# Setup arithmetic on the Pool engine (gate clamp and low parts of the split weights) issued as smaller instructions

A Trainium2 kernel in raw Bass, reviewed for correctness before it was run.

## The reference

~~~python
import numpy as np
import jax
import jax.numpy as jnp
def _softmax(x, axis=-1):
    return jax.nn.softmax(x, axis=axis)
def _gelu(x):
    return jax.nn.gelu(x, approximate=True)
def _silu(x):
    return jax.nn.silu(x)
def _sigmoid(x):
    return jax.nn.sigmoid(x)
def _layernorm(x, axis=-1, eps=1e-05):
    m = jnp.mean(x, axis=axis, keepdims=True)
    v = jnp.var(x, axis=axis, keepdims=True)
    return (x - m) / jnp.sqrt(v + eps)
def _scatter_add(tgt, idx, src, axis=0):
    return tgt.at[idx].add(src)
def _segment_sum(src, seg, n):
    return jax.ops.segment_sum(src, seg, n)
kernel_name = 'mk_adaln_d1_jaxref_r8_40eb2f'
def setup_inputs(seed: int=0):
    np.random.seed(seed)
    _w = jnp.asarray
    def _L0_attn_setup():
        import jax, jax.numpy as jnp
        import numpy as np
        N_Q, N_KV = (16, 4)
        def _rope(x):
            d = x.shape[-1]
            T = x.shape[-2]
            inv_freq = 1.0 / 10000.0 ** (jnp.arange(d // 2, dtype=jnp.float32) * 2.0 / d)
            emb = jnp.arange(T, dtype=jnp.float32)[:, None] * inv_freq[None, :]
            cos, sin = (jnp.cos(emb), jnp.sin(emb))
            x1, x2 = (x[..., 0::2], x[..., 1::2])
            return jnp.concatenate([x1 * cos - x2 * sin, x1 * sin + x2 * cos], axis=-1)
        key = jax.random.key(seed)
        ks = jax.random.split(key, 5)
        B, T, C = (4, 256, 256)
        g = N_Q // N_KV
        Ckv = C // g
        s = 0.02
        return {'x': jax.random.normal(ks[0], (B, T, C), dtype=jnp.float32), 'Wq': jax.random.normal(ks[1], (C, C), dtype=jnp.float32) * s, 'bq': jnp.zeros((C,), dtype=jnp.float32), 'Wk': jax.random.normal(ks[2], (C, Ckv), dtype=jnp.float32) * s, 'bk': jnp.zeros((Ckv,), dtype=jnp.float32), 'Wv': jax.random.normal(ks[3], (C, Ckv), dtype=jnp.float32) * s, 'bv': jnp.zeros((Ckv,), dtype=jnp.float32), 'Wo': jax.random.normal(ks[4], (Ckv, C), dtype=jnp.float32) * s, 'bo': jnp.zeros((C,), dtype=jnp.float32)}
    _L0_attn_in = _L0_attn_setup()
    def _L0_ffn_setup():
        import jax, jax.numpy as jnp
        import numpy as np
        B, T, D, FF = (4, 256, 256, 704)
        EPS = 1e-06
        def rmsnorm(x, w):
            var = jnp.mean(jnp.square(x), axis=-1, keepdims=True)
            return x * jax.lax.rsqrt(var + EPS) * w
        key = jax.random.key(seed)
        ks = jax.random.split(key, 9)
        s = 0.02
        return {'hidden_states': jax.random.normal(ks[0], (B, T, D), jnp.float32), 'w_router': jax.random.normal(ks[1], (D,), jnp.float32) * s, 'b_router': jnp.zeros((), jnp.float32), 'norm1_w': jnp.ones((D,), jnp.float32), 'wv': jax.random.normal(ks[2], (D, D), jnp.float32) * s, 'bv': jnp.zeros((D,), jnp.float32), 'wo': jax.random.normal(ks[3], (D, D), jnp.float32) * s, 'norm2_w': jnp.ones((D,), jnp.float32), 'w_gate': jax.random.normal(ks[4], (D, FF), jnp.float32) * s, 'w_up': jax.random.normal(ks[5], (D, FF), jnp.float32) * s, 'w_down': jax.random.normal(ks[6], (FF, D), jnp.float32) * s}
    _L0_ffn_in = _L0_ffn_setup()
    _L0_c = _w((lambda *s: np.random.randn(*s).astype(np.float32) * 0.05)(4, 256))
    _L0_wmod = _w((lambda *s: np.random.randn(*s).astype(np.float32) * 0.05)(256, 6 * 256) * 256 ** (-0.5))
    _d = {'L0_attn_x': _L0_attn_in['x'], 'L0_attn_Wq': _L0_attn_in['Wq'], 'L0_attn_bq': _L0_attn_in['bq'], 'L0_attn_Wk': _L0_attn_in['Wk'], 'L0_attn_bk': _L0_attn_in['bk'], 'L0_attn_Wv': _L0_attn_in['Wv'], 'L0_attn_bv': _L0_attn_in['bv'], 'L0_attn_Wo': _L0_attn_in['Wo'], 'L0_attn_bo': _L0_attn_in['bo'], 'L0_ffn_w_router': _L0_ffn_in['w_router'], 'L0_ffn_b_router': _L0_ffn_in['b_router'], 'L0_ffn_norm1_w': _L0_ffn_in['norm1_w'], 'L0_ffn_wv': _L0_ffn_in['wv'], 'L0_ffn_bv': _L0_ffn_in['bv'], 'L0_ffn_wo': _L0_ffn_in['wo'], 'L0_ffn_norm2_w': _L0_ffn_in['norm2_w'], 'L0_ffn_w_gate': _L0_ffn_in['w_gate'], 'L0_ffn_w_up': _L0_ffn_in['w_up'], 'L0_ffn_w_down': _L0_ffn_in['w_down'], 'L0_c': _L0_c, 'L0_wmod': _L0_wmod}
    _x0 = _d['L0_attn_x']
    _d['L0_attn_x'] = jax.random.normal(jax.random.fold_in(jax.random.key(seed), 1), (4, 1024, 256), dtype=_x0.dtype)
    del _x0
    return _d
def reference(L0_attn_x, L0_attn_Wq, L0_attn_bq, L0_attn_Wk, L0_attn_bk, L0_attn_Wv, L0_attn_bv, L0_attn_Wo, L0_attn_bo, L0_ffn_w_router, L0_ffn_b_router, L0_ffn_norm1_w, L0_ffn_wv, L0_ffn_bv, L0_ffn_wo, L0_ffn_norm2_w, L0_ffn_w_gate, L0_ffn_w_up, L0_ffn_w_down, L0_c, L0_wmod):
    def _L0_attn_ref(x, Wq, bq, Wk, bk, Wv, bv, Wo, bo):
        import jax, jax.numpy as jnp
        import numpy as np
        N_Q, N_KV = (16, 4)
        def _rope(x):
            d = x.shape[-1]
            T = x.shape[-2]
            inv_freq = 1.0 / 10000.0 ** (jnp.arange(d // 2, dtype=jnp.float32) * 2.0 / d)
            emb = jnp.arange(T, dtype=jnp.float32)[:, None] * inv_freq[None, :]
            cos, sin = (jnp.cos(emb), jnp.sin(emb))
            x1, x2 = (x[..., 0::2], x[..., 1::2])
            return jnp.concatenate([x1 * cos - x2 * sin, x1 * sin + x2 * cos], axis=-1)
        B, T, C = x.shape
        g = N_Q // N_KV
        d = C // N_Q
        q = (x @ Wq + bq).reshape(B, T, N_Q, d).transpose(0, 2, 1, 3)
        k = (x @ Wk + bk).reshape(B, T, N_KV, d).transpose(0, 2, 1, 3)
        v = (x @ Wv + bv).reshape(B, T, N_KV, d).transpose(0, 2, 1, 3)
        q = _rope(q)
        k = _rope(k)
        qg = q.reshape(B, N_KV, g, T, d)
        scores = jnp.einsum('bhgnd,bhsd->bhns', qg, k) * (1.0 / jnp.sqrt(jnp.float32(d)))
        mask = jnp.tril(jnp.ones((T, T), dtype=bool))
        att = jax.nn.softmax(jnp.where(mask, scores, -jnp.inf), axis=-1)
        y = jnp.einsum('bhns,bhsd->bhnd', att, v)
        y = y.transpose(0, 2, 1, 3).reshape(B, T, C // g)
        return y @ Wo + bo
    def _L0_ffn_ref(hidden_states, w_router, b_router, norm1_w, wv, bv, wo, norm2_w, w_gate, w_up, w_down):
        import jax, jax.numpy as jnp
        import numpy as np
        B, T, D, FF = (4, 256, 256, 704)
        EPS = 1e-06
        def rmsnorm(x, w):
            var = jnp.mean(jnp.square(x), axis=-1, keepdims=True)
            return x * jax.lax.rsqrt(var + EPS) * w
        x = hidden_states
        scores = jnp.einsum('btd,d->bt', x, w_router) + b_router
        routed = jax.nn.sigmoid(scores) > 0.5
        h1 = rmsnorm(x, norm1_w)
        v = jnp.einsum('btd,de->bte', h1, wv) + bv
        attn = jnp.einsum('bte,ed->btd', v, wo)
        h = x + attn
        h2 = rmsnorm(h, norm2_w)
        mlp = jnp.einsum('btf,fd->btd', jax.nn.silu(h2 @ w_gate) * (h2 @ w_up), w_down)
        processed = h + mlp
        return jnp.where(routed[..., None], processed, x)
    x = L0_attn_x
    mod = (_silu(L0_c) @ L0_wmod).reshape(L0_c.shape[0], 6, 1, -1)
    sa, ca, ga, sb, cb, gb = (mod[:, 0], mod[:, 1], mod[:, 2], mod[:, 3], mod[:, 4], mod[:, 5])
    ga = (2 * (ga >= 0) - 1) * jnp.maximum(jnp.abs(ga), 0.25)
    gb = (2 * (gb >= 0) - 1) * jnp.maximum(jnp.abs(gb), 0.25)
    h = _layernorm(x, axis=-1) * (1 + ca) + sa
    x = x + ga * _L0_attn_ref(h, L0_attn_Wq, L0_attn_bq, L0_attn_Wk, L0_attn_bk, L0_attn_Wv, L0_attn_bv, L0_attn_Wo, L0_attn_bo)
    h = _layernorm(x, axis=-1) * (1 + cb) + sb
    x = x + gb * _L0_ffn_ref(h, L0_ffn_w_router, L0_ffn_b_router, L0_ffn_norm1_w, L0_ffn_wv, L0_ffn_bv, L0_ffn_wo, L0_ffn_norm2_w, L0_ffn_w_gate, L0_ffn_w_up, L0_ffn_w_down)
    return x
_drawn_inputs = setup_inputs
def setup_inputs(seed=0):
    import zlib
    import numpy as np
    out = dict(_drawn_inputs(seed))
    spreads = {'L0_attn_bq': (0.0, 0.8),
     'L0_attn_bk': (0.0, 0.8),
     'L0_attn_bv': (0.0, 0.8),
     'L0_attn_bo': (0.0, 0.331),
     'L0_ffn_norm1_w': (1.0, 0.6),
     'L0_ffn_bv': (0.0, 0.8),
     'L0_ffn_norm2_w': (1.0, 0.6)}
    factors = {'L0_attn_Wq': 8.0,
     'L0_attn_Wk': 8.0,
     'L0_attn_Wv': 8.0,
     'L0_attn_Wo': 8.0,
     'L0_ffn_w_router': 4.046,
     'L0_ffn_wv': 3.128,
     'L0_ffn_wo': 2.968,
     'L0_ffn_w_gate': 8.0,
     'L0_ffn_w_up': 8.0,
     'L0_ffn_w_down': 8.0}
    for name, (base, spread) in spreads.items():
        noise = np.random.default_rng([zlib.crc32(name.encode()), seed]).standard_normal(out[name].shape)
        drawn = base * np.exp(spread * noise) if base else spread * noise
        out[name] = jnp.asarray(drawn.astype(out[name].dtype))
    for name, factor in factors.items():
        out[name] = (out[name] * factor).astype(out[name].dtype)
    return out
~~~

## The kernel before

This version passed the check below.

Parts that the change does not touch are left out, as marked.

~~~python
from contextlib import ExitStack
import concourse.bass as bass
import numpy as np
from concourse import mybir
F32 = mybir.dt.float32
F32R = mybir.dt.float32r
BF16 = mybir.dt.bfloat16
ALU = mybir.AluOpType
ACT = mybir.ActivationFunctionType
AX = mybir.AxisListType
P = 128
B, T, C = 4, 1024, 256
N_Q, H = 16, 4
G = N_Q // H
D = C // N_Q
HALF = D // 2
FF = 704
KB = C // P
NT = T // P
NJ = NT // 2
CH = 512
NC = T // CH
TPC = CH // P
QKV = 3 * H * D
FB = FF // P
FR = FF - FB * P
NF = FB + 1
GUB = 2 * FB + 1
W1N = C + 2
HR = 64
QK = 3 * D
QKM = QK + 2
WB = H * D + 33
NEG = -1.0e30
LN_EPS, RMS_EPS = 1e-5, 1e-6
V_CSL, V_SETW, V_MODC, V_SETB = 2, 3, 4, 5
M_SETW, M_SETB, M_MOD, M_FWVT, M_W1 = 1, 2, 3, 4, 5
C_IDENT, C_ZERO = 3, 5
NX = 3
WARM, WIDE = 14, CH // (2 * KB * B)
FILL = {('qkv', 0): 6}
HALVES = slice(0, CH // 2), slice(CH // 2, CH)
MAX_UNITS = []
for qt in range(NT):
    for k0 in range(0, (qt + 1) * P, CH):
        kn = min(CH, (qt + 1) * P - k0)
        MAX_UNITS += [(qt, k0, kn, (0, 1))] if 2 * kn <= CH else [(qt, k0, kn, (0,)), (qt, k0, kn, (1,))]
MAX_END = [sum(u[0] < (c + 1) * TPC for u in MAX_UNITS) for c in range(NC)]
P_UNITS = [(c, j, max(0, j - c * TPC) * P) for c in range(NC) for j in range((c + 1) * TPC)]
P_END = [sum(u[0] <= c for u in P_UNITS) for c in range(NC)]
DIAG = [n for n, (c, j, _) in enumerate(P_UNITS) if j >= c * TPC]
NP, ND, NM = len(P_UNITS), len(DIAG), len(MAX_UNITS)
PIECES = 2 * KB
NG = 3
PAIR_T = 2 * P
Z_PAIRS = 3
GROUPS = [(0, 1), (2, 3), (4, 5)]
LO_P = 1
PE_STEPS = dict(xT=NJ, qkv=NJ, stack=NJ, max=NM, mtT=NC, prob=2 * NP, pv=NP, yT=NC, ynT=NC, wo=NJ, hT=NJ,
                a=NT, h2T=NJ, gate=NJ * NG, up=NJ * NG, down=NT)
ACT_STEPS = dict(woh=1, xev=NJ, sthi=NC, stk=NJ, mrow=NC, exp=2 * NP, ycopy=NC, ynev=NC, ms1=NJ, hhi=NJ, ms2=NT, h2=NT, h2hi=NJ,
                 sil=NJ * NG, ffhi=NJ * NG)
DVE_STEPS = dict(wob=1, wol=1, stats=NC, qkvb=NJ, rope=NC, stlo=NC, mxr=NM, mneg=NC, ytm=NC, x1=NJ,
                 norm2=NJ, hlo=NJ, route=NT, h2lo=NJ, fft=NJ * NG, fflo=NJ * (NG - 1), sum=NT)
POOL_STEPS = dict(rstd1=NC, norm1=NT, pmask=ND, rstd2=NJ, rs1=NJ, rs2=NJ, ffl=NJ, fin=NJ)
SP_STEPS = dict(ldx=NC, ldW=1, ldB=1, ldG=1, mrd=NC, store=NJ)
S_STEPS = dict(setw=1, vmodc=1, setb=1, asetw=1, asetb=1, amod=1, afwv=1, aw1=1, pmodc=1, pmod=1, pprep0=1, pprep1=1, aprep=PIECES, awd=1,
               pzero=1, vkeys=1, gmod=1, gw1=1, gprep=PIECES, gwd=1)
COUNT = PE_STEPS | ACT_STEPS | DVE_STEPS | POOL_STEPS | SP_STEPS
SINGLE, PAIR = 1, 2
BANKS = dict(xT=SINGLE, qkv=SINGLE, stack=PAIR, max=PAIR, mtT=SINGLE, prob=PAIR, pv=SINGLE, yT=SINGLE,
             ynT=SINGLE, wo=SINGLE, hT=SINGLE, a=SINGLE, h2T=SINGLE, gate=SINGLE, up=SINGLE, down=SINGLE)
def rows_of(kind, b, n, e):
    return slice(e * HR, (e + 1) * HR) if (kind, b, n) in ON_ROWS else slice(0, P)
def claims(kind, n):
    return kind in BANKS and (kind != "pv" or P_UNITS[n][1] == 0)
# ... lines 77 to 86 left out
ORDER = """
# ... lines 88 to 147 left out
ON_ROWS = set()
# ... lines 149 to 161 left out
STEPS = steps()
# ... lines 163 to 176 left out
BANK, BEFORE = banks_of(STEPS)
def adaln_layer(nc, x, Wq, bq, Wk, bk, Wv, bv, Wo, bo, w_router, b_router, n1, f_wv, f_bv, f_wo, n2,
                w_gate, w_up, w_down, c_in, wmod, rope_cos, rope_sin, out):
    ctx = ExitStack()
    with ctx:
        ctx.enter_context(nc.allow_non_contiguous_dma(reason="short vectors laid over partitions"))
        def sb(name, shape, dt=F32):
            return ctx.enter_context(nc.sbuf_tensor(name, shape, dt))
        def sem(name):
            return ctx.enter_context(nc.semaphore(name))
        mod_dram = nc.dram_tensor("mod_scratch", [B, 4 * C], F32, kind="Internal").ap()
# ... lines 188 to 199 left out
        mrT = wo_mr[P - 32:P - 32 + 2 * H].rearrange("p a c -> p (a c)")
        W1hi = sb("W1hi", [P, KB, W1N], F32R)
        W1lo = sb("W1lo", [P, KB, W1N], F32R)
        b1 = sb("b1", [P, C])
        brout = sb("brout", [P, 1])
        guhi = sb("guhi", [P, KB, GUB, P], F32R)
        gulo = sb("gulo", [P, KB, GUB, P], F32R)
        wdhi = sb("wdhi", [P, NF, C], F32R)
        wdlo = sb("wdlo", [P, NF, C], F32R)
        n1col = sb("n1col", [P, KB])
        n2col = sb("n2col", [P, KB])
# ... lines 211 to 223 left out
        PT = sb("PT", [P, 2, H, CH])
# ... lines 225 to 228 left out
        QKT = sb("QKT", [P, 2 + H, T], F32R)
        V = sb("V", [P, NT, H, 2 * D])
# ... lines 231 to 251 left out
        def placed(name, shape, dt=F32):
            return stretch.enter_context(nc.sbuf_tensor(name, shape, dt))
        with ExitStack() as stretch:
            wg_st = placed("wg_st", [P, KB, FF])
            wu_st = placed("wu_st", [P, KB, FF])
            w1_st = placed("w1_st", [P, KB, W1N])
            fwvT = placed("fwvT", [P, KB, C])
        gTh = sb("gTh", [P, 2, KB, PAIR_T], F32R)
# ... lines 260 to 270 left out
        ffhi = sb("ffhi", [P, 2, NF, PAIR_T], F32R)
        fflo = sb("fflo", [P, 2, FB, PAIR_T], F32R)
        pairs = [ctx.enter_context(nc.psum_tensor(f"banks{n}", [P, 2, CH], F32)) for n in range(4)]
        def bank(n):
# ... lines 275 to 279 left out
        cT, cth, csl = (zbuf[:, 0, 0, n * 8:n * 8 + 8].rearrange("p (k b) -> p k b", k=KB) for n in range(3))
        wd_st = xres[:, 2, 0:NF, :]
        gabs = xres[0:B, 2, NF:NT, :]
        modr = PT[0:B, 0, 0:2, :].rearrange("b a n -> b (a n)")
        gsgn = PT[0:B, 0, 3, :].rearrange("b (m n) -> b m n", m=2)
        l_small, l_qkv, l_bias, l_c, l_modc, l_mod, l_ffn, l_gu, l_wd = (sem(n) for n in (
            "l_small", "l_qkv", "l_bias", "l_c", "l_modc", "l_mod", "l_ffn", "l_gu", "l_wd"))
        s_const = sem("s_const")
        s_setA, s_setV, s_setP = sem("s_setA"), sem("s_setV"), sem("s_setP")
        s_setG, s_setM, s_gmod, s_keys = sem("s_setG"), sem("s_setM"), sem("s_gmod"), sem("s_keys")
        s_modw = sem("s_modw")
        s_last = sem("s_last")
        s_w1 = sem("s_w1")
        s_x, s_modB, s_gate, s_modW = [[sem(f"s_xin{c}{m}") for m in range(NX)] for c in range(NC)], sem("s_modB"), [sem(f"s_gateb{m}") for m in range(2)], sem("s_modW")
        s_mr = [sem(f"s_mrd{c}") for c in range(NC)]
        s_out = [sem(f"s_out{c}") for c in range(NC)]
        N = dict(COUNT)
        N |= dict(vchain=0, pchain=0)
        S = {n: sem("s_" + n) for n in N} | dict(setM=s_setM)
        N |= dict(setM=0)
        def flat(ap):
            return ap.rearrange("p k n -> p (k n)")
        def by_block(ap):
            return ap.rearrange("p (k n) -> p k n", k=KB)
        pieces = [((w[:, k, 0:FB * P], k, slice(j * FB, (j + 1) * FB), slice(0, P)),
                   (w[:, k, FB * P:FF], k, slice(2 * FB, GUB), slice(j * FR, (j + 1) * FR)))
                  for k in range(KB) for j, w in enumerate((wg_st, wu_st))]
        staged = [w for k in range(KB) for w in (wg_st, wu_st)]
# ... lines 308 to 310 left out
        def _(sp):
# ... lines 312 to 335 left out
            sp.dma_start(bvcol[:], f_bv.rearrange("(k p) -> p k", p=P)).then_inc(l_ffn, 16)
            sp.dma_start(w1_st[:, :, C], w_router.rearrange("(k p) -> p k", p=P)).then_inc(l_ffn, 16)
            sp.dma_start(wd_st[:, 0:FB, :], w_down[0:FB * P, :].rearrange("(k p) n -> p k n", p=P)).then_inc(l_wd, 16)
            sp.dma_start(wd_st[0:FR, FB, :], w_down[FB * P:FF, :]).then_inc(l_wd, 16)
            sp.dma_start(wd_st[FR:P, FB, :], w_down[FB * P:FF, :]).then_inc(l_wd, 16)
            sp.dma_start(wg_st[:], w_gate.rearrange("(k p) n -> p k n", p=P)).then_inc(l_gu, 16)
            sp.dma_start(wu_st[:], w_up.rearrange("(k p) n -> p k n", p=P)).then_inc(l_gu, 16)
            for c in range(NC):
                load_x(1, c)
            sp.wait_ge(s_gmod, 1)
            sp.dma_start(mod_dram, modr).then_inc(s_modw, 16)
            sp.wait_ge(s_modw, 16)
            for kind, b, n, _ in STEPS:
# ... lines 349 to 363 left out
                    sp.dma_start(gate_b[:, b % 2, :], mod_dram[bass.ds(b, 1), 3 * C:4 * C].rearrange(
                        "o n -> (o n)").partition_broadcast(P)).then_inc(s_gate[b % 2], 16)
                elif kind == "ldx" and b > 1:
                    if b == NX - 1:
                        sp.wait_ge(s_setG, weights_split)
                    elif b >= NX:
                        sp.wait_ge(s_out[n], 16 * NJ // NC * (b - NX + 1))
                    load_x(b, n)
                elif kind == "mrd":
                    wait("mrow", n + 1)
                    for h in range(H):
                        at = HR * (h % 2) + QK
                        sp.dma_start(QKT[at:at + 2, h // 2, n * CH:(n + 1) * CH].bitcast(F32), mrT[2 * h:2 * h + 2, :]
                                     ).then_inc(s_mr[n], 16)
                elif kind == "store":
                    if b < B - 1 or n < NJ - 1:
                        wait("fin", n + 1)
                    else:
                        sp.wait_ge(s_last, 1)
                    sp.dma_start(out[bass.ds(b, 1), n * PAIR_T:(n + 1) * PAIR_T, :].rearrange("o (t p) c -> p (o t) c", p=P),
                                 xres[:, b % NX, 2 * n:2 * n + 2, :]).then_inc(s_out[n * NC // NJ], 16)
            for c in range(NC):
                sp.wait_ge(s_out[c], 16 * B * NJ // NC)
        @block.gpsimd
        def _(pool):
            pool.memset(ident[:], 0.0)
            pool.memset(mask_qk[:], 0.0)
            pool.memset(expo[:], -0.5)
            pool.memset(eps_ln[:], LN_EPS)
            pool.memset(eps_rms[:], RMS_EPS).then_inc(s_const, 1)
            pool.wait_ge(s_const, 1)
            pool.affine_select(out=ident[:], in_=ident[:], compare_op=ALU.not_equal, fill=1.0, base=0,
                               pattern=[[-1, P]], channel_multiplier=1)
            pool.affine_select(out=mask_qk[:], in_=mask_qk[:], compare_op=ALU.is_ge, fill=NEG, base=0,
                               pattern=[[-1, P]], channel_multiplier=1).then_inc(s_const, 1)
            pool.wait_ge(s_const, 2)
            pool.tensor_copy(ident_b[:], ident[:]).then_inc(s_const, 1)
            chained = [0]
            def then(i):
                i.then_inc(S["pchain"], 1)
                chained[0] += 1
                pool.wait_ge(S["pchain"], chained[0])
            def rsqrt(dst, src, eps, done):
                then(pool.tensor_tensor(dst, src, eps, ALU.add))
                pool.tensor_tensor(dst, dst, expo[:, 0:dst.shape[1]], ALU.pow).then_inc(done, 1)
            for kind, b, n, _ in STEPS:
                two = slice(2 * n, 2 * n + 2)
                ring = slice(2 * n % TPC, 2 * n % TPC + 2)
                def wait(name, k):
                    pool.wait_ge(S[name], b * N[name] + k)
                def earlier(name, k):
                    if b > 0:
                        pool.wait_ge(S[name], (b - 1) * N[name] + k)
                def over_two(row):
                    return row.unsqueeze(1).to_broadcast([P, 2, C])
                if kind == "pzero":
                    pool.memset(V[:], 0.0)
                    pool.memset(stk[:], 0.0).then_inc(s_const, 1)
                    pool.wait_ge(s_const, C_ZERO - 1)
                    pool.memset(stk[:, :, H:2 * H, QK:QKM], 1.0)
                    pool.memset(V[:, :, :, D:D + 1], 1.0).then_inc(s_const, 1)
                elif kind == "gmod":
                    pool.wait_ge(s_setM, M_MOD)
                    rows = modr.rearrange("b (v n) -> b v n", v=4)
                    gates = rows[:, 0:4:3, :]
                    pool.tensor_scalar(rows[:, 2, :], rows[:, 2, :], 1.0, 1.0, ALU.mult, ALU.add)
                    then(pool.tensor_scalar(gsgn, gates, 0.0, 2.0, ALU.is_ge, ALU.mult))
                    then(pool.tensor_scalar(gsgn, gsgn, 1.0, -1.0, ALU.mult, ALU.add))
                    then(pool.tensor_tensor(gabs, gsgn, gates, ALU.mult))
                    then(pool.tensor_scalar(gabs, gabs, 3.0e38, 0.25, ALU.min, ALU.max))
                    pool.tensor_tensor(gates, gsgn, gabs, ALU.mult).then_inc(s_gmod, 1)
                elif kind == "gw1":
                    pool.wait_ge(s_setM, M_W1 + 1)
                    pool.tensor_tensor(flat(W1lo[:]), flat(w1_st[:]), flat(W1hi[:]).bitcast(F32), ALU.subtract
                                       ).then_inc(s_w1, 1)
                elif kind == "gprep":
                    pool.wait_ge(s_setA, 2 * n + 3)
                    for src, k, blk, cols in pieces[n]:
                        hi = guhi[:, k, blk, cols]
                        i = pool.tensor_tensor(gulo[:, k, blk, cols], src.rearrange(
                            "p (f n) -> p f n", n=hi.shape[2]), hi.bitcast(F32), ALU.subtract)
                    i.then_inc(s_setG, 1)
                elif kind == "gwd":
                    pool.wait_ge(s_setA, 2 * PIECES + 2)
                    pool.tensor_tensor(wdlo[:], wd_st, wdhi[:].bitcast(F32), ALU.subtract).then_inc(s_setG, 1)
                elif kind == "rstd1":
                    wait("stats", n + 1)
                    earlier("norm1", (n + 1) * TPC)
                    ts = slice(n * TPC, (n + 1) * TPC)
                    then(pool.tensor_scalar(nmean[:, ts], mv1[:, ts, 0], -1.0, 0.0, ALU.mult, ALU.add))
                    rsqrt(rstd1[:, ts], mv1[:, ts, 1], eps_ln[:, ts], S["rstd1"])
                elif kind == "norm1":
                    wait("rstd1", n // TPC + 1)
                    if n >= TPC:
                        wait("xT", (n - TPC) // 2 + 1)
                    else:
                        earlier("xT", (NT + n - TPC) // 2 + 1)
                    pool.tensor_scalar(xn[:, n % TPC, :], xres[:, b % NX, n, :], nmean[:, n:n + 1], rstd1[:, n:n + 1],
                                       ALU.add, ALU.mult).then_inc(S["norm1"], 1)
                elif kind == "pmask":
                    u = DIAG[n]
                    wait("exp", 2 * (u + 1))
                    block_ = PT[:, u % 2, :, 0:P]
                    pool.affine_select(out=block_, in_=block_, compare_op=ALU.is_ge, fill=0.0, base=0,
                                       pattern=[[0, H], [1, P]], channel_multiplier=-1).then_inc(S["pmask"], 1)
                elif kind == "rstd2":
                    wait("x1", n + 1)
                    rsqrt(rstd2[:, two], mv2[:, two, 1], eps_ln[:, two], S["rstd2"])
                elif kind == "rs1":
                    wait("ms1", n + 1)
                    rsqrt(rs[:, 0, two], ms[:, 0, two], eps_rms[:, two], S["rs1"])
                elif kind == "rs2":
                    wait("ms2", 2 * n + 2)
                    rsqrt(rs[:, 1, two], ms[:, 1, two], eps_rms[:, two], S["rs2"])
                elif kind == "ffl":
                    m = n * NG + LO_P
                    wait("ffhi", m + 1)
                    blocks = slice(GROUPS[LO_P][0], GROUPS[LO_P][1] + 1)
                    lo, hi = flat(fflo[:, n % 2, blocks, :]), flat(ffhi[:, n % 2, blocks, :]).bitcast(F32)
                    for half in HALVES:
                        i = pool.tensor_tensor(lo[:, half], fft[:, m % 2, half], hi[:, half], ALU.subtract)
                    i.then_inc(S["ffl"], 1)
                elif kind == "fin" and (b, n) == (B - 1, NJ - 1):
                    continue
                elif kind == "fin":
                    wait("sum", 2 * n + 2)
                    if n == 0:
                        pool.wait_ge(s_gate[b % 2], 16 * (b // 2) + 16)
                    z = zbuf[:, (b * NJ + n) % Z_PAIRS]
                    x = xres[:, b % NX, two, :]
                    pool.tensor_tensor(z[:, 0], z[:, 0], gate_b[:, b % 2, :], ALU.mult)
                    then(pool.tensor_tensor(z[:, 1], z[:, 1], gate_b[:, b % 2, :], ALU.mult))
                    pool.tensor_tensor(x[:, 0], x[:, 0], z[:, 0], ALU.add)
                    pool.tensor_tensor(x[:, 1], x[:, 1], z[:, 1], ALU.add).then_inc(S["fin"], 1)
        @block.tensor
        def _(pe):
            def three_pass(o, hi, lo, whi, wlo, first, last):
                pe.matmul(o, hi, whi, start=first, stop=False)
                pe.matmul(o, hi, wlo, start=False, stop=False)
                return pe.matmul(o, lo, whi, start=False, stop=last)
            pe.wait_ge(s_const, C_IDENT)
            for _ in range(WARM):
                pe.matmul(bank(7)[:, 0:P], ident[:], ident[:], start=True, stop=True)
            for kind, b, n, _ in STEPS:
                def wait(name, k):
                    pe.wait_ge(S[name], b * N[name] + k)
                def free(kind, n):
                    for ahead, name, k in BEFORE[kind, b, n]:
                        pe.wait_ge(S[name], ahead * N[name] + k)
                def fill(kind, n):
                    free(kind, n)
                    for _ in range(FILL.get((kind, n), 0) if b == 0 else 0):
                        pe.matmul(of(kind, b, n)[:, 0:P], ident[:], ident[:], start=True, stop=True)
                if kind == "pmodc":
                    pe.wait_ge(s_setV, V_CSL)
# ... lines 519 to 669 left out
                elif kind == "a":
                    wait("hlo", n // 2 + 1)
                    if b == 0 and n == 0:
                        pe.wait_ge(s_w1, 1)
                    free(kind, n)
                    o = of(kind, b, n)
                    for k in range(KB):
                        i = three_pass(o[:, 0:W1N], hTh[:, n % 2, k, :], hTl[:, n % 2, k, :],
                                       W1hi[:, k, :], W1lo[:, k, :], k == 0, k == KB - 1)
                    i.then_inc(S["a"], 1)
                elif kind == "h2T":
# ... lines 681 to 688 left out
                elif kind in ("gate", "up"):
                    j, g = n // NG, n % NG
                    wait("h2lo", j + 1)
                    if b == 0 and n == 0:
                        pe.wait_ge(s_setG, weights_split)
                    free(kind, n)
                    o = of(kind, b, n)
                    blocks = [f if kind == "gate" else FB + f for f in GROUPS[g] if f < FB]
                    if kind == "gate" and g == NG - 1:
                        blocks.append(2 * FB)
                    for m, blk in enumerate(blocks):
                        for k in range(KB):
                            out_ = o[:, m * PAIR_T:(m + 1) * PAIR_T]
                            gh, gl = gTh[:, j % 2, k, :], gTl[:, j % 2, k, :]
                            pe.matmul(out_, guhi[:, k, blk, :], gh, start=(m == 0 and k == 0), stop=False)
                            pe.matmul(out_, guhi[:, k, blk, :], gl, start=False, stop=False)
                            i = pe.matmul(out_, gulo[:, k, blk, :], gh, start=False,
                                          stop=(m == len(blocks) - 1 and k == KB - 1))
                    i.then_inc(S[kind], 1)
                elif kind == "down":
# ... lines 709 to 711 left out
                    o = of(kind, b, n)[:, 0:C]
                    hi, lo = ffhi[:, j % 2, :, t * P:(t + 1) * P], fflo[:, j % 2, :, t * P:(t + 1) * P]
                    for f in range(FB):
                        if f == GROUPS[LO_P][0]:
                            wait("ffl", j + 1)
                        elif f == GROUPS[NG - 1][0]:
                            wait("fflo", j * (NG - 1) + 2)
                        three_pass(o, hi[:, f, :], lo[:, f, :], wdhi[:, f, :], wdlo[:, f, :], f == 0, False)
                    pe.matmul(o, hi[:, FB, :], wdhi[:, FB, :], start=False, stop=False)
                    pe.matmul(o, hi[:, FB, :], wdlo[:, FB, :], start=False, stop=True).then_inc(S["down"], 1)
        @block.scalar
        def _(act):
# ... lines 724 to 730 left out
            for kind, b, n, _ in STEPS:
# ... lines 732 to 754 left out
                elif kind == "afwv":
                    act.wait_ge(s_setP, 3)
                    act.activation(flat(fwvT[:]), bank(3), ACT.Copy).then_inc(s_setM, 1)
                elif kind == "aw1":
                    act.wait_ge(s_setP, 4)
                    for k in range(KB):
                        act.activation(w1_st[:, k, 0:C], bank(k)[:, 0:C], ACT.Copy, scale=n1col[:, k:k + 1])
                    act.activation(b1[:], bank(2)[:, 0:C], ACT.Copy).then_inc(s_setM, 1)
                    act.wait_ge(s_setM, M_W1)
                    act.activation(W1hi[:], w1_st[:], ACT.Copy).then_inc(s_setM, 1)
                elif kind == "aprep":
                    if n == 0:
# ... lines 767 to 770 left out
                    act.wait_ge(s_setA, 2 * n + 2)
                    for src, k, blk, cols in pieces[n]:
                        hi = guhi[:, k, blk, cols]
                        i = act.activation(hi, src.rearrange("p (f n) -> p f n", n=hi.shape[2]), ACT.Copy)
                    i.then_inc(s_setA, 1)
                elif kind == "awd":
                    act.wait_ge(l_wd, 48)
                    act.activation(wdhi[:], wd_st, ACT.Copy).then_inc(s_setA, 1)
                elif kind == "woh":
                    wait("wob", 1)
# ... lines 781 to 807 left out
                elif kind == "stk":
# ... lines 809 to 812 left out
                    o = both("stack", b, n).rearrange("p t (q n) -> p q t n", q=4)
                    cols = slice(n * PAIR_T, (n + 1) * PAIR_T)
                    for rows, to, q in ((slice(0, P), slice(0, 2), 0), (slice(0, HR), slice(2, 2 + H, 2), 2),
                                        (slice(HR, P), slice(3, 2 + H, 2), 2)):
                        i = act.activation(QKT[rows, to, cols].rearrange("p q (t n) -> p q t n", t=2),
                                           o[rows, q:q + 2], ACT.Copy)
                    i.then_inc(S["stk"], 1)
# ... lines 820 to 882 left out
                elif kind == "h2hi":
                    wait("h2T", n + 1)
                    if b == 0 and n == 0:
                        act.wait_ge(s_setG, weights_split)
                    if n >= 2:
                        wait("gate", (n - 1) * NG)
                        wait("up", (n - 1) * NG)
                    else:
                        earlier("gate", (NJ + n - 1) * NG)
                        earlier("up", (NJ + n - 1) * NG)
                    act.activation(flat(gTh[:, n % 2]), of("h2T", b, n), ACT.Copy
                                   ).then_inc(S["h2hi"], 1)
                elif kind == "sil":
# ... lines 896 to 907 left out
                elif kind == "ffhi":
# ... lines 909 to 915 left out
                    if g < NG - 1:
                        i = act.activation(flat(ffhi[:, j % 2, f:f + 2, :]), fft[:, n % 2, :], ACT.Copy)
                    else:
                        act.activation(ffhi[:, j % 2, f, :], fft[:, n % 2, 0:PAIR_T], ACT.Copy)
                        i = act.activation(ffhi[0:FR, j % 2, FB, :], fft[0:FR, n % 2, PAIR_T:CH], ACT.Copy)
                    i.then_inc(S["ffhi"], 1)
        @block.vector
        def _(dve):
# ... lines 924 to 936 left out
            def low_done(wait, m):
# ... lines 938 to 940 left out
                else:
                    wait("fflo", j * (NG - 1) + (2 if g > LO_P else 1))
            dve.memset(w1_st[:, :, C + 1:C + 2], 0.0)
            dve.memset(yTo[H * D:WB].bitcast(F32), 1.0)
            dve.memset(Wo_l[H * D:WB].bitcast(F32), 0.0)
            dve.wait_ge(s_setA, 1)
            setup_then(dve.scalar_tensor_tensor(csl, cth, 1.0, cT, ALU.add, ALU.mult))
            assert setup(dve.tensor_scalar(csl, csl, 0.5, None, ALU.mult)) == V_CSL
            for kind, b, n, _ in STEPS:
                def wait(name, k):
# ... lines 951 to 976 left out
                elif kind == "wob":
                    if b == 0:
                        dve.wait_ge(l_small, 80)
                    dve.wait_ge(s_modW, b * 16 + 16)
                    dve.tensor_tensor(Wo_b[:], Wo_raw[:], Wo_b[:], ALU.mult).then_inc(S["wob"], 1)
                elif kind == "wol":
                    wait("woh", 1)
                    dve.tensor_tensor(Wo_l[0:H * D], Wo_b[0:H * D], Wo_h[0:H * D].bitcast(F32), ALU.subtract)
                    dve.tensor_tensor(Wo_l[H * D:H * D + 1], Wo_b[H * D:H * D + 1], Wo_l[WB - 1:WB].bitcast(F32),
                                      ALU.subtract).then_inc(S["wol"], 1)
                elif kind == "stats":
                    dve.wait_ge(s_x[n][b % NX], 16 * (b // NX) + 16)
# ... lines 989 to 1019 left out
                elif kind == "rope":
# ... lines 1021 to 1027 left out
                    else:
# ... lines 1029 to 1031 left out
                        if b == 0:
                            dve.wait_ge(s_const, C_ZERO)
                    ts = slice(n * TPC, (n + 1) * TPC)
                    cs = cos_t[:, ts, :].unsqueeze(2).to_broadcast([P, TPC, 2 * H, HALF])
                    sn = sin_t[:, ts, :].unsqueeze(2).to_broadcast([P, TPC, 2 * H, HALF])
                    ev, od = qk[:, :, :, 0, :], qk[:, :, :, 1, :]
                    for m, (u, v) in enumerate(((ev, cs), (od, sn), (ev, sn), (od, cs))):
                        i = dve.tensor_tensor(rt[:, m], u, v, ALU.mult)
                    then(i)
                    dve.tensor_tensor(rot[:, :, :, 0:HALF], rt[:, 0], rt[:, 1], ALU.subtract)
                    dve.tensor_tensor(rot[:, :, :, HALF:D], rt[:, 2], rt[:, 3], ALU.add).then_inc(S["rope"], 1)
                elif kind == "stlo":
                    wait("sthi", n + 1)
                    dve.tensor_tensor(stk[:, :, 0:H, 2 * D:3 * D].bitcast(F32R), rot[:, :, 0:H, :],
                                      stk[:, :, 0:H, 0:D], ALU.subtract)
                    dve.tensor_tensor(stk[:, :, H:2 * H, D:2 * D].bitcast(F32R), rot[:, :, H:2 * H, :],
                                      stk[:, :, H:2 * H, 0:D], ALU.subtract).then_inc(S["stlo"], 1)
                elif kind == "mxr":
                    qt, k0, kn, at = MAX_UNITS[n]
                    wait("max", n + 1)
                    qs = slice(at[0], at[-1] + 1)
                    dst = mx[:, qt, :, qs] if qt < TPC else mxp[:, qt, :, qs, k0 // CH]
                    dve.tensor_reduce(dst, both("max", b, n)[:, :, 0:len(at) * kn].rearrange(
                        "p e (m k) -> p e m k", k=kn), AX.X, ALU.max).then_inc(S["mxr"], 1)
                elif kind == "mneg":
                    ts = slice(n * TPC, (n + 1) * TPC)
                    wait("mxr", MAX_END[n])
                    earlier("mtT", n + 1)
                    if n > 0:
                        then(dve.tensor_reduce(mx[:, ts, :, :], mxp[:, ts, :, :, :], AX.X, ALU.max))
                    by_head = mx[:, ts, :, :].rearrange("p t e q -> p t q e")
                    hi, lo = (mt[:, ts, :, m].rearrange("p t (q e) -> p t q e", q=2) for m in range(2))
                    for q in range(2):
                        i = dve.tensor_scalar(hi[:, :, q].bitcast(F32R), by_head[:, :, q], -1.0, None, ALU.mult)
                    then(i)
                    for q in range(2):
                        i = dve.scalar_tensor_tensor(lo[:, :, q].bitcast(F32R), by_head[:, :, q], -1.0, hi[:, :, q],
                                                     ALU.mult, ALU.subtract)
                    i.then_inc(S["mneg"], 1)
                elif kind == "ytm":
# ... lines 1072 to 1077 left out
                    then(dve.reciprocal(rc[:], o[:, :, :, D]))
                    hi, y = ytm[:, :, 0:H * D], ytm[:, :, H * D:2 * H * D]
                    then(dve.tensor_tensor(y.rearrange("p t (h d) -> p t h d", h=H), o[:, :, :, 0:D],
                                           rc[:].unsqueeze(3).to_broadcast([P, TPC, H, D]), ALU.mult))
                    then(dve.tensor_copy(hi.bitcast(F32R), y))
                    dve.tensor_tensor(y, y, hi, ALU.subtract).then_inc(S["ytm"], 1)
                elif kind == "x1":
                    wait("wo", n + 1)
                    two = slice(2 * n, 2 * n + 2)
                    then(dve.tensor_tensor(xres[:, b % NX, two, :], of("wo", b, n).rearrange("p (t c) -> p t c", t=2),
                                           xres[:, b % NX, two, :], ALU.add))
# ... lines 1089 to 1095 left out
                elif kind == "norm2":
# ... lines 1097 to 1103 left out
                    for t in range(2 * n, 2 * n + 2):
                        i = dve.scalar_tensor_tensor(hbuf[:, t % TPC, :], xres[:, b % NX, t, :], mv2[:, t, 0:1],
                                                     modB[:, 1, :], ALU.subtract, ALU.mult)
                    then(i)
                    for t in range(2 * n, 2 * n + 2):
                        i = dve.scalar_tensor_tensor(hbuf[:, t % TPC, :], hbuf[:, t % TPC, :], rstd2[:, t:t + 1],
                                                     modB[:, 0, :], ALU.mult, ALU.add)
                    i.then_inc(S["norm2"], 1)
                elif kind == "hlo":
                    wait("hhi", n + 1)
                    dve.tensor_tensor(hTl[:].rearrange("p t k n -> p (t k n)"), of("hT", b, n),
                                      hTh[:].rearrange("p t k n -> p (t k n)").bitcast(F32), ALU.subtract
                                      ).then_inc(S["hlo"], 1)
                elif kind == "route":
# ... lines 1118 to 1122 left out
                    dve.tensor_scalar(r_yes[:, b % 2, n:n + 1], o[:, C:C + 1], brout[:], 0.0, ALU.add, ALU.is_gt)
                    then(dve.scalar_tensor_tensor(dl[:, n % 2, :], o[:, 0:C], rs[:, 0, n:n + 1], b1[:], ALU.mult,
                                                  ALU.add))
                    dve.scalar_tensor_tensor(zbuf[:, (b * NJ + n // 2) % Z_PAIRS, n % 2, :], dl[:, n % 2, :],
                                             r_yes[:, b % 2, n:n + 1], hbuf[:, n % TPC, :], ALU.mult, ALU.add
                                             ).then_inc(S["route"], 1)
                elif kind == "h2lo":
                    wait("h2hi", n + 1)
                    dve.tensor_tensor(flat(gTl[:, n % 2]), of("h2T", b, n), flat(gTh[:, n % 2]).bitcast(F32),
                                      ALU.subtract).then_inc(S["h2lo"], 1)
                elif kind == "fft":
                    wait("sil", n + 1)
# ... lines 1135 to 1139 left out
                    if n % NG < NG - 1:
                        i = dve.tensor_tensor(fft[:, n % 2, :], sil[:, n % 2, :], of("up", b, n), ALU.mult)
                    else:
                        dve.tensor_tensor(fft[:, n % 2, 0:PAIR_T], sil[:, n % 2, 0:PAIR_T],
                                          of("up", b, n)[:, 0:PAIR_T], ALU.mult)
                        i = dve.tensor_tensor(fft[0:FR, n % 2, PAIR_T:CH], sil[FR:P, n % 2, PAIR_T:CH],
                                              of("gate", b, n)[FR:P, PAIR_T:CH], ALU.mult)
                    i.then_inc(S["fft"], 1)
                elif kind == "fflo":
# ... lines 1149 to 1151 left out
                    if g < NG - 1:
                        i = dve.tensor_tensor(flat(fflo[:, j % 2, 0:2, :]), fft[:, m % 2, :],
                                              flat(ffhi[:, j % 2, 0:2, :]).bitcast(F32), ALU.subtract)
                    else:
                        dve.tensor_tensor(fflo[:, j % 2, FB - 1, :], fft[:, m % 2, 0:PAIR_T],
                                          ffhi[:, j % 2, FB - 1, :].bitcast(F32), ALU.subtract)
                        i = dve.tensor_tensor(ffhi[FR:P, j % 2, FB, :], fft[0:FR, m % 2, PAIR_T:CH],
                                              ffhi[0:FR, j % 2, FB, :].bitcast(F32), ALU.subtract)
                    i.then_inc(S["fflo"], 1)
                elif kind == "sum":
                    wait("down", n + 1)
                    z = zbuf[:, (b * NJ + n // 2) % Z_PAIRS, n % 2, :]
                    i = dve.scalar_tensor_tensor(z, of("down", b, n)[:, 0:C], r_yes[:, b % 2, n:n + 1], z, ALU.mult,
                                                 ALU.add)
                    if b < B - 1 or n < NT - 2:
                        i.then_inc(S["sum"], 1)
                    else:
                        i.then_inc(S["sum"], 1)
                        dve.wait_ge(S["sum"], b * N["sum"] + n + 1)
                        then(dve.tensor_tensor(z, z, gate_b[:, b % 2, :], ALU.mult))
                        i = dve.tensor_tensor(xres[:, b % NX, n, :], xres[:, b % NX, n, :], z, ALU.add)
                        if n == NT - 1:
                            i.then_inc(s_last, 1)
_INS = ["L0_attn_x", "L0_attn_Wq", "L0_attn_bq", "L0_attn_Wk", "L0_attn_bk", "L0_attn_Wv", "L0_attn_bv", "L0_attn_Wo",
# ... lines 1176 to 1183 left out
def kernel(**inputs):
# ... lines 1185 to 1190 left out
    args = [nc.dram_tensor(f"in_{n}", a.shape, mybir.dt.from_np(a.dtype), kind="ExternalInput").ap()
            for n, a in arrays.items()]
    out = nc.dram_tensor("out_x", (B, T, C), F32, kind="ExternalOutput").ap()
# ... lines 1194 to 1197 left out
~~~

## The change

The one-time Pool work that builds the clamped gates and the low halves of the router, gate/up and down weights is cut into shorter `tensor_tensor` instructions. Each former instruction becomes a short loop over gate, `k` block, pair of column blocks or down-weight block. Only the last instruction of each loop raises the semaphore, so the waiters keep their counts. Shorter Pool instructions hold the SBUF port pair shared with the Vector engine for less time at once.

~~~diff
--- before.py
+++ after.py
@@ -430,23 +430,30 @@
                     then(pool.tensor_scalar(gsgn, gates, 0.0, 2.0, ALU.is_ge, ALU.mult))
                     then(pool.tensor_scalar(gsgn, gsgn, 1.0, -1.0, ALU.mult, ALU.add))
                     then(pool.tensor_tensor(gabs, gsgn, gates, ALU.mult))
                     then(pool.tensor_scalar(gabs, gabs, 3.0e38, 0.25, ALU.min, ALU.max))
-                    pool.tensor_tensor(gates, gsgn, gabs, ALU.mult).then_inc(s_gmod, 1)
+                    for v in range(2):
+                        i = pool.tensor_tensor(gates[:, v], gsgn[:, v], gabs[:, v], ALU.mult)
+                    i.then_inc(s_gmod, 1)
                 elif kind == "gw1":
                     pool.wait_ge(s_setM, M_W1 + 1)
-                    pool.tensor_tensor(flat(W1lo[:]), flat(w1_st[:]), flat(W1hi[:]).bitcast(F32), ALU.subtract
-                                       ).then_inc(s_w1, 1)
+                    for k in range(KB):
+                        i = pool.tensor_tensor(W1lo[:, k], w1_st[:, k], W1hi[:, k].bitcast(F32), ALU.subtract)
+                    i.then_inc(s_w1, 1)
                 elif kind == "gprep":
                     pool.wait_ge(s_setA, 2 * n + 3)
                     for src, k, blk, cols in pieces[n]:
-                        hi = guhi[:, k, blk, cols]
-                        i = pool.tensor_tensor(gulo[:, k, blk, cols], src.rearrange(
-                            "p (f n) -> p f n", n=hi.shape[2]), hi.bitcast(F32), ALU.subtract)
+                        hi, lo = guhi[:, k, blk, cols], gulo[:, k, blk, cols]
+                        full = src.rearrange("p (f n) -> p f n", n=hi.shape[2])
+                        for f in range(0, hi.shape[1], 2):
+                            part = slice(f, min(f + 2, hi.shape[1]))
+                            i = pool.tensor_tensor(lo[:, part], full[:, part], hi[:, part].bitcast(F32), ALU.subtract)
                     i.then_inc(s_setG, 1)
                 elif kind == "gwd":
                     pool.wait_ge(s_setA, 2 * PIECES + 2)
-                    pool.tensor_tensor(wdlo[:], wd_st, wdhi[:].bitcast(F32), ALU.subtract).then_inc(s_setG, 1)
+                    for f in range(FB + 1):
+                        i = pool.tensor_tensor(wdlo[:, f], wd_st[:, f], wdhi[:, f].bitcast(F32), ALU.subtract)
+                    i.then_inc(s_setG, 1)
                 elif kind == "rstd1":
                     wait("stats", n + 1)
                     earlier("norm1", (n + 1) * TPC)
                     ts = slice(n * TPC, (n + 1) * TPC)
~~~

## The check

The check is the build for the chip, then a run in the instruction-level simulator with its race detector on. The run must end, and the outputs must be finite and agree with the reference within bounds. The ways it can end:

A. it passes
B. a data race: two accesses to the same memory (SBUF, PSUM or DRAM) that nothing orders, a PSUM bank conflict among them
C. a semaphore race: a wait that different increments can meet, or an increment or clear that is not ordered with a wait and can change what the wait sees
D. deadlock or hang: instructions wait on each other for ever, whether the build finds the cycle, the simulator stops, or the run times out
E. NaN or inf turns up in an output or on the way
F. wrong values: finite, but they differ from the reference by more than the check allows
G. a read of memory that was never written or still holds another tile's data, or an access out of bounds
H. the build refuses the kernel: no space, an operand or instruction that the hardware rules do not allow, or a check of the builder such as low-precision accumulation
I. the chip stops the program with an error

## The review, before the run

**Completion signals.** This carries the most risk, because most of the new instructions signal nothing.
- `gmod` has 2 final multiplies and one increment of `s_gmod`. `gw1` has 2 and one of `s_w1`. `gwd` has 6 and one of `s_setG`.
- Each `gprep` trip has 3 + 1 instructions and one increment of `s_setG`. Over `PIECES` = 4 trips that is 16 instructions instead of 8, and still 4 increments.
- `s_setG` therefore still receives 4 + 1 from these steps, so `weights_split` needs no change. `s_gmod` and `s_w1` still reach 1.
- In every case `i.then_inc` stands after the loop and hangs on the last instruction.

**Does the last completion cover the earlier ones?** The Trainium skill's GPSIMD reference says a Q7 core starts the next instruction once its own share of the current one is done, and an instruction completes when all eight cores have finished. The last completion thus implies the earlier ones.

The passing version already relied on this. Old `gprep` issued two instructions per trip with one increment, `ffl` signals after two halves, and `pzero` signals after two memsets.

**Pool after Pool.** The hazard that the GPSIMD reference names is a read of partitions that another core wrote in the preceding instruction. The pieces of each loop write disjoint columns, and none reads another piece's output. In `gmod`, the multiplies read `gsgn` and `gabs`, whose writers all go through `then(...)`, which waits on `pchain`. That chain is untouched.

**Readers.**
- SP waits `sp.wait_ge(s_gmod, 1)` before sending `modr` to DRAM.
- PE waits `pe.wait_ge(s_w1, 1)` before the first `a`, and `pe.wait_ge(s_setG, weights_split)` before the first gate or up.
- All these counts still mean that the whole range is written.

**Reuse of staging space.**
- `wd_st` and `gabs` lie in `xres[:, 2]`. The load for `b == NX - 1` waits for `weights_split`, which the last `gwd` piece still completes.
- `gTh` is allocated after the `stretch` block closes and may cover `wg_st`. `h2hi` waits on the same count at its first step.
- `w1_st` is still protected by `s_w1`, raised after both `k` reads.

**Inputs ready.**
- `gw1` still waits `M_W1 + 1` = 6, the increment of the `W1hi` activation.
- `gprep` still waits `2 * n + 3`, and `gwd` still waits `2 * PIECES + 2`.
- Each loop sits below its old wait, and no piece reads outside the old range.

**Shapes and coverage.**
- `gates = rows[:, 0:4:3, :]` is [4, 2, 256]. `gsgn` is 512 columns viewed as [4, 2, 256]. `gabs` is `xres[0:B, 2, 6:8, :]`. Index `v` gives [4, 256] in all three.
- `W1lo[:, k]`, `w1_st[:, k]` and `W1hi[:, k]` are each [128, 258], and `KB` = 2 covers them.
- The first `gprep` entry has `hi` [128, 5, 128] and `full` 640 = 5 × 128. Parts 0:2, 2:4 and 4:5 cover it, with `min` stopping at 5.
- The second entry has `hi` [128, 1, 64] and `full` [128, 1, 64], giving the single part 0:1.
- `wdlo` and `wd_st` have `NF` = 6 blocks, and `range(FB + 1)` gives 0 to 5. Block 5 has both partition halves loaded, 0:64 and 64:128.

**Dtypes and numerics.** Low outputs stay F32R, the high operand is still bitcast to F32, and each element gets the same subtraction or product. No PSUM operand reaches Pool. The arithmetic is elementwise, so splitting cannot change a value.

**Names.** `k`, `v`, `f`, `lo`, `full` and `part` are local. `n` and `b` of the step loop are not overwritten, and `wait` takes its own `k`.

**Deadlock.** No wait is added, and engine program order is otherwise the same.

**Least trusted place.** It is the `gprep` loop, with its uneven last part and its many unsignalled writes into `gulo`. The numbers above close it. What remains is hidden code that might depend on Pool timing, and no visible line does.

Chances: A 95%, B 2%, C 0.5%, D 0.5%, E 0.3%, F 0.6%, G 0.4%, H 0.6%, I 0.1%.

Forecast: A.

## The result

The version passed the check. It also gave the right result on a Trainium2 chip.

## Which parts matter

Each of these was run through the same check:

- the change without its part at lines 434 to 438 (from `pool.tensor_tensor(gates, gsgn, gabs, ALU.mult).then_inc(s_gmod, 1)`) of the kernel before: passed the check
- the change without its part at lines 442 to 444 (from `hi = guhi[:, k, blk, cols]`) of the kernel before: passed the check
- the change without its part at lines 448 to 448 (from `pool.tensor_tensor(wdlo[:], wd_st, wdhi[:].bitcast(F32), ALU.subtract)`) of the kernel before: passed the check

## Why

The change replaces each of four groups of Pool `tensor_tensor` work with shorter instructions over the same elements. The old and new forms are interchangeable. Leaving out the `gmod` and `gw1` parts together (lines 434 to 438), the `gprep` part or the `gwd` part still passed the check, and so did the version before and the full version. No run left out `gmod` alone or `gw1` alone.

**Signals.** Each loop raises its semaphore once, after the loop.
- `gmod` issues two multiplies and one `i.then_inc(s_gmod, 1)`.
- `gw1` issues two subtractions and one `i.then_inc(s_w1, 1)`.
- `gprep` issues 3 + 1 instructions per trip and one `i.then_inc(s_setG, 1)`, so four trips still give four increments.
- `gwd` issues six subtractions and one increment.

Every increment keeps its old position in the sequence, so `weights_split` keeps its meaning whatever its value. That definition is in lines left out.

**What the last signal covers.** The Trainium skill's "GPSIMD Engine Reference" says a core begins the next instruction after finishing its own share of the current one, and that completion needs all eight cores. By inference from this, completion of the last piece covers the earlier pieces. The version before relied on this too, with two instructions and one increment per `gprep` trip.

A `then_inc` inside the `gwd` loop would have raised `s_setG` six times. `sp.wait_ge(s_setG, weights_split)` could then let the x load overwrite `wd_st` while later blocks were still being read (not run).

**Pool after Pool.** Pieces of one loop write disjoint columns and read no other piece's output. In `gmod`, the writers of `gsgn` and `gabs` go through `then(...)`, which waits on `pchain` before the final multiplies. Dropping `then` from the clamp of `gabs` would leave the multiplies reading it with no wait (not run).

**Coverage.** An unwritten low part would be NaN in the simulator.
- `gprep` with five blocks takes parts 0:2, 2:4 and 4:5; with one block it takes 0:1.
- `gwd` runs `range(FB + 1)`, blocks 0 to 5. With `range(FB)`, block 5 of `wdlo` would stay unwritten, and `pe.matmul(o, hi[:, FB, :], wdlo[:, FB, :], start=False, stop=True)` would read it (not run).
- `gw1` covers both `k` blocks.

**Indexing.** `gates = rows[:, 0:4:3, :]` selects rows 0 and 3, and `gates[:, v]` stays within that selection. Writing `rows[:, v]` would have hit rows 0 and 1, leaving the gate in row 3 unclamped and row 1 wrong (not run).

**Numbers.** The operation, the operands and the output dtype are unchanged for each element, so splitting alters no value.

The evidence does not settle whether the shorter instructions save time. No timing is shown.

## On a chip

The GPSIMD reference says the eight Pool cores are not held together between instructions, so a pass in the simulator does not by itself prove that unsignalled pieces are safe on silicon. Here the pieces are independent by the code, and the chip run gave the right result. No timing on the chip is shown.

## The review in hindsight

The forecast of A was right. The deciding step was to count instructions and increments separately: "16 instructions instead of 8, and still 4 increments". The review joined this to the rule that the last completion covers earlier pieces, and to the fact that the earlier `gprep` already worked that way.

The second deciding step was to write out the uneven ranges: 2:4 then 4:5 in `gprep`, and 0 to 5 in `gwd`. That closed the place named as least trusted. The run without the `gprep` part also passed, so the old and new loops there behave alike under the check.

The review speaks of `s_setG` needing no change to `weights_split` without its definition being visible. The conclusion is still sound, because every increment keeps its rank and covers the same writes.

## What to carry to other kernels

When one signalled compute instruction becomes a loop of smaller ones on the same engine, count the increments afresh and check that the single signal sits on the last piece. A split DMA is different: completion is not FIFO per issuing engine, so the completion of the last need not cover the others. On Pool, check also that no piece reads or writes what another piece writes, since consecutive Pool instructions are no barrier between the cores. Then write out the index ranges, the odd last one included, and compare their union with the old operand.
